# A change to a kernel

A Trainium2 kernel in Tile. Each change is traced through the code before it is run; then its result is given, and at the end why.

## The inputs

From the reference program:

~~~python
kernel_name = 'mk_recurrent_d1_jaxref_r8_8e566e'
~~~

The reference program's inputs, by name, type and shape:

~~~text
L0_attn_inputs: float32 [8, 512, 128]
L0_attn_W_qkv: float32 [128, 4096]
L0_attn_W_out: float32 [2048, 128]
L0_ffn_gate_w: float32 [128, 8]
L0_ffn_gate_b: float32 [8]
L0_ffn_w1: float32 [8, 128, 512]
L0_ffn_b1: float32 [8, 512]
L0_ffn_w2: float32 [8, 512, 128]
L0_ffn_b2: float32 [8, 128]
~~~

## The kernel

This version passes the check below. Lines that stand in the diff are not repeated here, as marked.

~~~python
# ... lines 1 to 5 stand in the diff
from concourse import mybir
# ... lines 7 to 12 stand in the diff
AX = mybir.AxisListType
PSUM = bass.MemoryType.PSUM
DRAM = bass.MemoryType.DRAM
B, S, D = 8, 512, 128
NH, HD = 32, 64
NPAIR = NH // 2
E, FF = 8, 512
NT = B * S // 128
WSC = 64.0
# ... lines 22 to 212 stand in the diff
    nc.vector.memset(zer, 0.0)
    NB = 3
# ... lines 215 to 244 stand in the diff
        if r == 1:
            t1 = wk.tile([128, 2, 2, 512], F16, tag="t1", name=f"t1_{t}", bufs=3)
            t2 = t2s[(t // 2) % NB]
            for j in range(2):
                h = slice(64 * j, 64 * j + 64)
                dma(t1[0:64, :, j, :], qh[h])
                dma(t1[64:128, :, j, :], qh[h])
            for j in range(2):
                h = slice(64 * j, 64 * j + 64)
                dma(t2[0:64, :, j, :], ql[h])
            for a in range(2):
                st["q", t - 1 + a] = (t1[:, a], t2[:, a])
# ... lines 257 to 266 stand in the diff
        kb = kbs[(t // 2) % NB]
        for j in range(2):
            h = slice(64 * j, 64 * j + 64)
            dma(ka[0:64, j, :], kh[h])
            dma(ka[64:128, j, :], kl[h])
            dma(kb[0:64, j, :], kh[h])
        for j in range(2):
            st["k", t + j] = (ka[:, j, :], kb[:, j, :])
# ... lines 275 to 281 stand in the diff
        v = st["vt"]
# ... lines 283 to 293 stand in the diff
            return []
# ... lines 295 to 305 stand in the diff
        t1, _ = st["q", t]
        ka, _ = st["k", t]
        if ("m", t) not in st:
            st["m", t] = wk.tile([128, 8], F32, tag="m", name=f"m{t}")
        m = st["m", t]
        ps = ps_ms.tile([128, 512], F32, tag="ms", name=f"mx{t}_{fill}")
        o = 0
        regs = []
        for j, i in fill:
            n = 128 * (i + 1)
            nc.tensor.matmul(ps[:, o : o + n], t1[:, j, 128 * i : 128 * i + 128], ka[:, 0:n],
                             start=True, stop=True)
            regs.append((j, i, o, n))
            o += n
        for j, i, o, n in regs:
            scr = wk.tile([128, 512], BF16, tag="scr", name=f"scr{t}_{j}_{i}")
            nc.vector.tensor_tensor_reduce(
                scr[:, 0:n], ps[:, o : o + n], tab[:, 2 * (p % 2) + j, 512 - n : 512],
                1.0, -3.0e38, ALU.add, ALU.max, m[:, 4 * j + i : 4 * j + i + 1])
    def max_pieces(t):
        if not 0 <= t < NTT:
            return []
        r = [lambda f=f: max_fill(t, f) for f in FILLS]
        def fin():
            mr = wk.tile([128, 8], F16, tag="mr", name=f"mr{t}")
            nc.vector.scalar_tensor_tensor(mr, st.pop(("m", t)), -1.0 / CM, nsq[:, t % 2, :],
                                           ALU.mult, ALU.add)
            st["mr", t] = mr
        r.append(fin)
        return r
    def mrow(t):
        if not 0 <= t < NTT:
            return
        ps = ps_ms.tile([8, 128], F16, tag="ms", name=f"mt{t}")
        nc.tensor.transpose(ps, st.pop(("mr", t)), id16)
        ms = wk.tile([8, 128], F16, tag="mT", name=f"mT{t}")
        nc.scalar.copy(ms, ps)
        dma(st["q", t][1][64:65].rearrange("o j c -> o (j c)"), ms)
    OFF = [384, 0, 1024, 896]
    def sc_mm(ps, t, j, kt, q0, n):
        t1, t2 = st["q", t]
        ka, kb = st["k", t]
        ks = slice(128 * kt, 128 * kt + 128)
        nc.tensor.matmul(ps, ka[:, ks], t1[:, j, q0 : q0 + n], start=True, stop=False)
        nc.tensor.matmul(ps, kb[:, ks], t2[:, j, q0 : q0 + n], start=False, stop=True)
    def exp(t, o, ps):
# ... lines 352 to 358 stand in the diff
        for a, kt in enumerate(kts):
            for j in range(2):
                sc_mm(ps[:, a, j, :], t, j, kt, 128 * kt, 128)
        f = ps.rearrange("p a j q -> p (a j) q")
        nc.vector.tensor_tensor(f, f, dmask.rearrange("p (o q) -> p o q", o=1).to_broadcast([128, 4, 128]),
                                ALU.min)
        if u == 0:
            o = P[:, :, 0:768].rearrange("p j (a c) -> p a j c", c=384)[:, :, :, 0:128]
        else:
            o = P[:, :, 896:1152].rearrange("p j (a c) -> p a j c", c=128)
        exp(t, o, ps)
    def sc_off(t, kt, js):
        P = st["P", t]
        n = 384 - 128 * kt
        ps = ps_sc.tile([128, len(js), n], F32, tag="sc", name=f"sco{t}_{kt}_{js[0]}")
        for a, j in enumerate(js):
            sc_mm(ps[:, a, :], t, j, kt, 128 * kt + 128, n)
        exp(t, P[:, js[0] : js[-1] + 1, OFF[kt] + 128 : OFF[kt] + 128 + n], ps)
    def presum(t):
        P = st["P", t]
        s = wk.tile([128, 2, 384], F32, tag="S", name=f"S{t}")
        a = OFF[0] + 128
        nc.gpsimd.tensor_add(s, P[:, :, a : a + 384], P[:, :, OFF[1] : OFF[1] + 384])
        nc.gpsimd.tensor_add(s[:, :, 128:384], s[:, :, 128:384], P[:, :, OFF[2] : OFF[2] + 256])
        nc.gpsimd.tensor_add(s[:, :, 256:384], s[:, :, 256:384], P[:, :, OFF[3] : OFF[3] + 128])
        st["S", t] = s
    def sc_pieces(t):
        if not 0 <= t < NTT:
            return []
        return [
            lambda: sc_diag(t, 0),
            lambda: sc_diag(t, 1),
            lambda: sc_off(t, 0, [0]),
            lambda: sc_off(t, 0, [1]),
            lambda: sc_off(t, 1, [0, 1]),
            lambda: (sc_off(t, 2, [0, 1]), presum(t)),
        ]
    def av_kt(t, kt):
        if kt == 0:
            st["av", t] = ps_av.tile([128, 512], F32, tag="av", name=f"av{t}")
        ps, P, v = st["av", t], st["P", t], st["v", t]
        n = 512 - 128 * kt
        for j in range(2):
            nc.tensor.matmul(ps[64 * j : 64 * j + 64, 128 * kt : 512], v[:, kt, :],
                             P[:, j, OFF[kt] : OFF[kt] + n], start=kt == 0, stop=kt == 3,
                             skip_group_check=True)
        if kt == 3:
            o = wk.tile([128, 512], F32, tag="O", name=f"O{t}", bufs=6)
            nc.scalar.copy(o, ps)
            st["O", t] = o
    def den(t):
        P, s = st.pop(("P", t)), st.pop(("S", t))
        ps = ps_ms.tile([128, 256], F32, tag="ms", name=f"den{t}")
        a = OFF[0]
        for j in range(2):
            nc.tensor.matmul(ps[64 * j : 64 * j + 32, 0:128], ones32, P[:, j, a : a + 128], start=True, stop=True,
                             skip_group_check=True)
        for j in range(2):
            nc.tensor.matmul(ps[64 * j : 64 * j + 32, 128:256], ones32, s[:, j, 0:128], start=True, stop=True,
                             skip_group_check=True)
# ... lines 419 to 425 stand in the diff
            r = wk.tile([128, 16], F32, tag="R", name=f"R{t}", bufs=3)
            dma(r, d[0:128:32].rearrange("p a f -> p (a f)"))
            st["R", t // 2] = r
    def av_pieces(t):
        if not 0 <= t < NTT:
            return []
        return [lambda kt=kt: av_kt(t, kt) for kt in range(4)] + [lambda: den(t)]
    def recip(g):
        if not 0 <= g < NTT // 2:
            return
        r = st.pop(("R", g))
        nc.vector.reciprocal(r, r)
        d2 = dr.tile([128, 16], F32, tag="d2", name=f"d2_{g}")
        dma(d2, r)
        rb = wk.tile([128, 2, 512], F32, tag="RB", name=f"RB{g}")
        f = d2.rearrange("(j h a b) f -> j a h (b f)", j=2, h=2, a=2)
        for j in range(2):
            for a in range(2):
                dma(rb[64 * j : 64 * j + 64, a, :].rearrange("p (h c) -> p h c", h=2),
                    f[j : j + 1, a].to_broadcast([64, 2, 256]))
        for a in range(2):
            st["RB", 2 * g + a] = rb[:, a, :]
    def normalise(t):
        if not 0 <= t < NTT:
            return
        o = st["O", t]
        nc.gpsimd.tensor_mul(o, o, st.pop(("RB", t)))
    def outproj(t):
        if not 0 <= t < NTT:
            return
        b, p = divmod(t, NPAIR)
        o = st.pop(("O", t))
        if p == 0:
# ... lines 459 to 489 stand in the diff
        for k in (("q", t), ("k", t), ("v", t - 1)):
            st.pop(k, None)
def _consts():
    f16, f32 = np.float16, np.float32
    c = np.arange(512)
    p = np.arange(128)
    tab = np.zeros((128, 4, 512), f32)
    rel = (c[None, :] - 384 - p[:, None]).astype(np.float64)
    us = [U0 * 2.0 ** (-(n + 1) / 4.0) for n in range(4)]
    for n in range(4):
        tab[:, n, :] = np.where(rel <= 0, us[n] * rel, -BIG)
    kq = p[:, None] <= p[None, :]
    dmask = np.where(kq, BIG, -BIG).astype(f32)
    kext = np.zeros((64, 2, 512), f16)
    for r in range(2):
        parts = []
        for j in range(2):
            v = us[2 * r + j] * c
            l3 = []
            for _ in range(3):
                h = v.astype(f16)
                l3.append(h)
                v = v - h.astype(np.float64)
            parts.append(l3)
        kext[0, r] = CM
        for n in range(3):
            for j in range(2):
                kext[1 + 2 * n + j, r] = parts[j][n]
    qext = np.zeros((64, 2, 512), f16)
    for n in range(3):
        for j in range(2):
            qext[1 + 2 * n + j, j] = 1.0
    nsq = np.zeros((128, 2, 8), f32)
    for r in range(2):
        for j in range(2):
# ... lines 525 to 539 stand in the diff
    for n, a in arrs:
        feed["in_" + n] = a
        args.append(nc.dram_tensor("in_" + n, a.shape, mybir.dt.from_np(a.dtype), kind="ExternalInput").ap())
    args.append(nc.dram_tensor("out_0", (B, S, D), F32, kind="ExternalOutput").ap())
    with tile.TileContext(nc) as tc:
        moe_attention(tc, *args)
    r = run_bass_kernel_spmd(nc, [feed], core_ids=[0])
    return r.results[0]["out_0"]
~~~

## The check

Each version is built for the chip and then run in the instruction-level simulator with its race detector on. The run must end, and the outputs must be finite and agree with the reference within bounds. A version can fail by a data race, a semaphore race, a deadlock, NaN or inf, wrong values, a read of memory that it has not written, or a refusal by the build. The simulator fills memory that was never written with NaN and refuses most reads of bytes that still belong to an earlier tile. Tile gives a tile its slot at its first write; tiles of one tag take their slots in the order in which the code first writes them, while other ready work may be reordered; a deadlock over slots is found when the kernel is built.

## Change 1, to the kernel above

~~~diff
--- before.py
+++ after.py
@@ -1,5 +1,6 @@
 import math
 from contextlib import ExitStack
+import ml_dtypes
 import numpy as np
 import concourse.bass as bass
 import concourse.tile as tile
@@ -7,6 +8,7 @@
 from concourse._compat import with_exitstack
 F32 = mybir.dt.float32
 F16 = mybir.dt.float16
+I32 = mybir.dt.int32
 BF16 = mybir.dt.bfloat16
 AF = mybir.ActivationFunctionType
 ALU = mybir.AluOpType
@@ -22,191 +24,122 @@
 U0 = 16.0
 CM = 16384.0
 BIG = 1.0e30
+TS = 256
+NTL = (2 * B * S + E * (TS - 1)) // TS
+NSLOT = NTL * TS
+NTH = B * S // TS
+SUB = TS // 128
 @with_exitstack
 def moe_attention(
     ctx: ExitStack,
     tc: tile.TileContext,
     x_d, wqkv_d, wout_d, gw_d, gb_d, w1_d, b1_d, w2_d, b2_d,
-    id_d, tab_d, dmask_d, kext_d, qext_d, nsq_d, iota_d,
+    id_d, tab_d, dmask_d, kext_d, qext_d, nsq_d, iota_d, up_d, thr_d, tau_d, par_d,
     out_d,
 ):
     nc = tc.nc
     cp = ctx.enter_context(tc.tile_pool(name="const", bufs=1))
-    def const(shape, dt, name):
-        return cp.tile(shape, dt, tag=name, name=name)
-    xf = x_d.rearrange("b (i p) d -> p (b i) d", p=128)
-    of = out_d.rearrange("b (i p) d -> p b i d", p=128)
-    ident = const([128, 128], F32, "ident")
-    nc.sync.dma_start(ident, id_d)
-    xTh = const([128, B * S], F16, "xTh")
-    xTl = const([128, B * S], F16, "xTl")
-    g_all = const([128, NT, D], F32, "g_all")
-    wqh = const([128, 4096], F16, "wqh")
-    wql = const([128, 4096], F16, "wql")
-    with tc.tile_pool(name="m1", bufs=1) as m1, tc.tile_pool(name="m2", bufs=2) as m2, \
-            tc.tile_pool(name="m3", bufs=3) as m3, \
-            tc.tile_pool(name="mps", bufs=4, space=PSUM) as mps, \
-            tc.tile_pool(name="mpo", bufs=2, space=PSUM) as mpo:
-        x_all = m1.tile([128, NT, D], F32, tag="x_all", name="x_all")
-        for c in range(8):
-            nc.sync.dma_start(x_all[:, 4 * c : 4 * c + 4, :], xf[:, 4 * c : 4 * c + 4, :])
-        gw = m1.tile([128, E], F32, tag="gw", name="gw")
-        nc.sync.dma_start(gw, gw_d)
-        gb = m1.tile([128, E], F32, tag="gb", name="gb")
-        nc.sync.dma_start(gb, gb_d.rearrange("(o e) -> o e", o=1).to_broadcast([128, E]))
-        iota = m1.tile([128, NT, E], F32, tag="iota", name="iota")
-        nc.sync.dma_start(iota, iota_d)
-        b1T = m1.tile([128, E, 4], F32, tag="b1T", name="b1T")
-        nc.sync.dma_start(b1T, b1_d.rearrange("e p c -> p e c"))
-        b2f = m1.tile([1, E, D], F32, tag="b2f", name="b2f")
-        nc.sync.dma_start(b2f, b2_d.rearrange("(o e) d -> o e d", o=1))
-        w1h = m1.tile([128, E, FF], F16, tag="w1h", name="w1h")
-        w1l = m1.tile([128, E, FF], F16, tag="w1l", name="w1l")
-        w2h = m1.tile([128, E, 4, D], F16, tag="w2h", name="w2h")
-        w2l = m1.tile([128, E, 4, D], F16, tag="w2l", name="w2l")
-        def load_split(h, l, src, nm):
-            st = m2.tile([128, 512], F32, tag="wst", name=nm, bufs=4)
-            nc.sync.dma_start(st, src)
-            nc.scalar.activation(h, st, AF.Copy, scale=WSC)
-            nc.vector.scalar_tensor_tensor(l, st, WSC, h, ALU.mult, ALU.subtract)
-        mv = m1.tile([128, NT, 2], F32, tag="mv", name="mv")
-        for n in range(NT):
-            st6 = m3.tile([128, 6], F32, tag="st6", name=f"st6_{n}")
-            nc.vector.bn_stats(st6, x_all[:, n, :])
-            nc.vector.bn_aggr(mv[:, n, :], st6)
-        eps = m1.tile([128, 1], F32, tag="eps", name="eps")
-        nc.vector.memset(eps, 1e-5)
-        rstd = m1.tile([128, NT], F32, tag="rstd", name="rstd")
-        nc.scalar.activation(rstd, mv[:, :, 1], AF.Sqrt, bias=eps)
-        nc.vector.reciprocal(rstd, rstd)
-        gwh = m1.tile([128, E], F16, tag="gwh", name="gwh")
-        gwl = m1.tile([128, E], F16, tag="gwl", name="gwl")
-        nc.vector.tensor_scalar(gwh, gw, WSC, None, ALU.mult)
-        nc.vector.scalar_tensor_tensor(gwl, gw, WSC, gwh, ALU.mult, ALU.subtract)
-        lg = m1.tile([128, NT, E], F32, tag="lg", name="lg")
-        for b in range(B):
-            pt = mps.tile([128, 512], F32, tag="mp", name=f"pt{b}")
-            for i in range(4):
-                n = 4 * b + i
-                xn = m3.tile([128, D], F32, tag="xn", name=f"xn{n}")
-                nc.vector.tensor_scalar(xn, x_all[:, n, :], mv[:, n, 0:1], rstd[:, n : n + 1],
-                                        ALU.subtract, ALU.mult)
-                nc.tensor.transpose(pt[:, 128 * i : 128 * i + 128], xn, ident)
-            c = slice(512 * b, 512 * b + 512)
-            nc.scalar.activation(xTh[:, c], pt, AF.Copy)
-            nc.vector.tensor_tensor(xTl[:, c], pt, xTh[:, c], ALU.subtract)
-            pg = mpo.tile([128, 4, E], F32, tag="po", name=f"pg{b}")
-            for i in range(4):
-                t = slice(512 * b + 128 * i, 512 * b + 128 * i + 128)
-                nc.tensor.matmul(pg[:, i, :], xTh[:, t], gwh, start=True, stop=False)
-                nc.tensor.matmul(pg[:, i, :], xTh[:, t], gwl, start=False, stop=False)
-                nc.tensor.matmul(pg[:, i, :], xTl[:, t], gwh, start=False, stop=True)
-            nc.vector.scalar_tensor_tensor(
-                lg[:, 4 * b : 4 * b + 4, :], pg, 1.0 / WSC,
-                gb.rearrange("p (o e) -> p o e", o=1).to_broadcast([128, 4, E]),
-                ALU.mult, ALU.add)
-            e = b
-            load_split(w1h[:, e, :], w1l[:, e, :], w1_d[e], f"w1s{e}")
-            load_split(w2h[:, e], w2l[:, e],
-                       w2_d[e].rearrange("(c p) d -> p c d", p=128), f"w2s{e}")
-        def m1t(nm, w=E):
-            return m1.tile([128, NT, w], F32, tag=nm, name=nm)
-        def bc(a):
-            return a.to_broadcast([128, NT, E])
-        mx = [m1t("mx0", 1), m1t("mx1", 1)]
-        oh = [m1t("oh0"), m1t("oh1")]
-        cand, idx = m1t("cand"), m1t("idx", 1)
-        cur = lg
-        for r in range(2):
-            nc.vector.tensor_reduce(mx[r], cur, AX.X, ALU.max)
-            nc.vector.tensor_tensor(cand, cur, bc(mx[r]), ALU.not_equal)
-            nc.vector.scalar_tensor_tensor(cand, cand, 8.0, iota, ALU.mult, ALU.add)
-            nc.vector.tensor_reduce(idx, cand, AX.X, ALU.min)
-            nc.vector.tensor_tensor(oh[r], iota, bc(idx), ALU.is_equal)
-            if r == 0:
-                cur = m1t("cur")
-                nc.vector.scalar_tensor_tensor(cur, oh[0], -BIG, lg, ALU.mult, ALU.add)
-        e2 = m1t("e2", 1)
-        nc.vector.tensor_sub(e2, mx[1], mx[0])
-        nc.scalar.activation(e2, e2, AF.Exp)
-        wt1 = m1t("wt1", 1)
-        nc.vector.tensor_scalar(wt1, e2, 1.0, None, ALU.add)
-        nc.vector.reciprocal(wt1, wt1)
-        nc.vector.tensor_mul(e2, e2, wt1)
-        comb = m1t("comb")
-        nc.vector.tensor_tensor(oh[0], oh[0], bc(wt1), ALU.mult)
-        nc.vector.tensor_tensor(oh[1], oh[1], bc(e2), ALU.mult)
-        nc.vector.tensor_add(comb, oh[0], oh[1])
-        b2h = m1.tile([1, E, D], F16, tag="b2h", name="b2h")
-        b2l = m1.tile([1, E, D], F16, tag="b2l", name="b2l")
-        nc.vector.tensor_scalar(b2h, b2f, WSC, None, ALU.mult)
-        nc.vector.scalar_tensor_tensor(b2l, b2f, WSC, b2h, ALU.mult, ALU.subtract)
-        one1 = m1.tile([1, 128], F16, tag="one1", name="one1")
-        nc.vector.memset(one1, 1.0)
-        nc.vector.tensor_scalar(comb, comb, 1.0 / WSC, None, ALU.mult)
-        def layer1(b, e):
-            c = slice(512 * b, 512 * b + 512)
-            hh = m2.tile([128, 4, 512], F16, tag="hh", name=f"hh{b}_{e}")
-            hl = m2.tile([128, 4, 512], F16, tag="hl", name=f"hl{b}_{e}")
-            for f in range(4):
-                fs = slice(128 * f, 128 * f + 128)
-                ph = mps.tile([128, 512], F32, tag="mp", name=f"ph{b}_{e}_{f}")
-                nc.tensor.matmul(ph, w1h[:, e, fs], xTh[:, c], start=True, stop=False)
-                nc.tensor.matmul(ph, w1h[:, e, fs], xTl[:, c], start=False, stop=False)
-                nc.tensor.matmul(ph, w1l[:, e, fs], xTh[:, c], start=False, stop=True)
-                h32 = m3.tile([128, 512], F32, tag="h32", name=f"h32{b}_{e}_{f}")
-                nc.scalar.activation(h32, ph, AF.Gelu, bias=b1T[:, e, f : f + 1], scale=1.0 / WSC)
-                nc.gpsimd.tensor_copy(hh[:, f, :], h32)
-                nc.vector.tensor_sub(hl[:, f, :], h32, hh[:, f, :])
-            return hh, hl
-        def layer2(b, e, hh, hl):
-            po = mpo.tile([128, 4, D], F32, tag="po", name=f"po{b}_{e}")
-            for i in range(4):
-                t = slice(128 * i, 128 * i + 128)
-                nc.tensor.matmul(po[:, i, :], one1, b2h[:, e, :], start=True, stop=False)
-                nc.tensor.matmul(po[:, i, :], one1, b2l[:, e, :], start=False, stop=False)
-                for f in range(4):
-                    nc.tensor.matmul(po[:, i, :], hh[:, f, t], w2h[:, e, f, :], start=False, stop=False)
-                    nc.tensor.matmul(po[:, i, :], hh[:, f, t], w2l[:, e, f, :], start=False, stop=False)
-                    nc.tensor.matmul(po[:, i, :], hl[:, f, t], w2h[:, e, f, :], start=False, stop=f == 3)
-            for i in range(4):
-                n = 4 * b + i
-                if e == 0:
-                    nc.vector.tensor_scalar(g_all[:, n, :], po[:, i, :], comb[:, n, e : e + 1], None, ALU.mult)
-                else:
-                    nc.vector.scalar_tensor_tensor(g_all[:, n, :], po[:, i, :], comb[:, n, e : e + 1],
-                                                   g_all[:, n, :], ALU.mult, ALU.add)
-        pend = None
-        for b in range(B):
-            for e in range(E):
-                r = layer1(b, e)
-                if pend is not None:
-                    layer2(*pend)
-                pend = (b, e, *r)
-                if b == 1:
-                    load_split(wqh[:, 512 * e : 512 * e + 512], wql[:, 512 * e : 512 * e + 512],
-                               wqkv_d[:, 512 * e : 512 * e + 512], f"wqs{e}")
-        layer2(*pend)
-        for b in range(B):
-            nc.scalar.activation(g_all[:, 4 * b : 4 * b + 4, :], g_all[:, 4 * b : 4 * b + 4, :], AF.Silu)
-    ap = ctx.enter_context(tc.tile_pool(name="ap", bufs=1))
     wk = ctx.enter_context(tc.tile_pool(name="wk", bufs=2))
     dr = ctx.enter_context(tc.tile_pool(name="dr", bufs=4, space=DRAM))
+    dc = ctx.enter_context(tc.tile_pool(name="dc", bufs=1, space=DRAM))
     ps_sc = ctx.enter_context(tc.tile_pool(name="ps_sc", bufs=3, space=PSUM))
     ps_ms = ctx.enter_context(tc.tile_pool(name="ps_ms", bufs=3, space=PSUM))
     ps_av = ctx.enter_context(tc.tile_pool(name="ps_av", bufs=1, space=PSUM))
     ps_out = ctx.enter_context(tc.tile_pool(name="ps_out", bufs=1, space=PSUM))
+    def dma(o, i):
+        nc.sync.dma_start(o, i)
     def acon(shape, dt, name, src=None):
-        t = ap.tile(shape, dt, tag=name, name=name)
+        t = cp.tile(shape, dt, tag=name, name=name)
         if src is not None:
-            nc.sync.dma_start(t, src)
+            dma(t, src)
         return t
-    tab = acon([128, 4, 512], F32, "tab", tab_d)
+    NTT = B * NPAIR
+    st = {}
+    xf = x_d.rearrange("b (i p) d -> p (b i) d", p=128)
+    of = out_d.rearrange("b (i p) d -> p b i d", p=128)
+    def load_x(b):
+        t = wk.tile([128, 4, D], F32, tag="xg", name=f"x{b}")
+        dma(t, xf[:, 4 * b : 4 * b + 4, :])
+        return t
+    x0 = load_x(0)
+    ident = acon([128, 128], F32, "ident", id_d)
+    wqh = acon([128, 4096], F16, "wqh")
+    wql = acon([128, 4096], F16, "wql")
+    def wst(src, nm):
+        t = wk.tile([128, 512], F32, tag="wst", name=nm)
+        dma(t, src)
+        return t
+    def split(h, l, t):
+        nc.scalar.activation(h, t, AF.Copy, scale=WSC)
+        nc.vector.scalar_tensor_tensor(l, t, WSC, h, ALU.mult, ALU.subtract)
+    def w_chunk(c):
+        cs = slice(512 * c, 512 * c + 512)
+        split(wqh[:, cs], wql[:, cs], wst(wqkv_d[:, cs], f"wq{c}"))
+    w_first = [(c, wst(wqkv_d[:, 512 * c : 512 * c + 512], f"wq{c}")) for c in (4, 0)]
+    gw = acon([128, E], F32, "gw", gw_d)
+    gb = acon([128, E], F32, "gb", gb_d.rearrange("(o e) -> o e", o=1).to_broadcast([128, E]))
+    id16 = acon([128, 128], F16, "id16")
+    nc.vector.tensor_copy(id16, ident)
+    eps = acon([128, 1], F32, "eps")
+    nc.vector.memset(eps, 1e-5)
+    mv = acon([128, NT, 2], F32, "mv")
+    rstd = acon([128, NT], F32, "rstd")
+    lg = acon([128, NT, E], F32, "lg")
+    xts = {}
+    xn_dr = dc.tile([B, 128, 4, 2 * D], F16, tag="xn_dr", name="xn_dr")
+    gwh = acon([128, E], F16, "gwh")
+    gwl = acon([128, E], F16, "gwl")
+    def stats(b, x):
+        for i in range(4):
+            n = 4 * b + i
+            s6 = wk.tile([128, 6], F32, tag="s6", name=f"s6_{n}")
+            nc.vector.bn_stats(s6, x[:, i, :])
+            nc.vector.bn_aggr(mv[:, n, :], s6)
+    def rst(n0, n1):
+        nc.scalar.activation(rstd[:, n0:n1], mv[:, n0:n1, 1], AF.Sqrt, bias=eps)
+        nc.vector.reciprocal(rstd[:, n0:n1], rstd[:, n0:n1])
+    def x_t(b, xr, tag):
+        ps = ps_ms.tile([128, 2, 512], F16, tag="ms", name=f"p{tag}{b}")
+        for a in range(2):
+            for i in range(4):
+                nc.tensor.transpose(ps[:, a, 128 * i : 128 * i + 128], xr[:, i, D * a : D * a + D], id16)
+        xt = wk.tile([128, 2, 512], F16, tag=tag, name=f"{tag}{b}", bufs=2 if tag == "xT" else 1)
+        nc.scalar.copy(xt, ps)
+        xts[b] = xt
+        return xt
+    def relay(b):
+        xr = wk.tile([128, 4, 2 * D], F16, tag="xr", name=f"xrr{b}", bufs=1)
+        dma(xr, xn_dr[b])
+        x_t(b, xr, "xT")
+    def ln(b, x):
+        xr = wk.tile([128, 4, 2 * D], F16, tag="xr", name=f"xr{b}", bufs=1)
+        for i in range(4):
+            n = 4 * b + i
+            nc.vector.tensor_scalar(x[:, i, :], x[:, i, :], mv[:, n, 0:1], rstd[:, n : n + 1],
+                                    ALU.subtract, ALU.mult)
+        nc.scalar.copy(xr[:, :, 0:D], x)
+        nc.vector.tensor_sub(xr[:, :, D : 2 * D], x, xr[:, :, 0:D])
+        dma(xn_dr[b], xr)
+        xt = x_t(b, xr, "xT" if b == 0 else "xTg")
+        pg = ps_ms.tile([128, 4, E], F32, tag="ms", name=f"pg{b}")
+        for i in range(4):
+            t = slice(128 * i, 128 * i + 128)
+            nc.tensor.matmul(pg[:, i, :], xt[:, 0, t], gwh, start=True, stop=False)
+            nc.tensor.matmul(pg[:, i, :], xt[:, 0, t], gwl, start=False, stop=False)
+            nc.tensor.matmul(pg[:, i, :], xt[:, 1, t], gwh, start=False, stop=True)
+        nc.vector.scalar_tensor_tensor(
+            lg[:, 4 * b : 4 * b + 4, :], pg, 1.0 / WSC,
+            gb.rearrange("p (o e) -> p o e", o=1).to_broadcast([128, 4, E]), ALU.mult, ALU.add)
+    nc.vector.tensor_scalar(gwh, gw, WSC, None, ALU.mult)
+    nc.vector.scalar_tensor_tensor(gwl, gw, WSC, gwh, ALU.mult, ALU.subtract)
+    stats(0, x0)
+    rst(0, 4)
+    ln(0, x0)
+    for c, t in w_first:
+        split(wqh[:, 512 * c : 512 * c + 512], wql[:, 512 * c : 512 * c + 512], t)
+    tab = acon([128, 4, 512], BF16, "tab", tab_d)
     dmask = acon([128, 128], F32, "dmask", dmask_d)
     nsq = acon([128, 2, 8], F32, "nsq", nsq_d)
-    wo = acon([128, NPAIR, D], F32, "wo", wout_d.rearrange("(p k) d -> k p d", k=128))
-    id16 = acon([128, 128], F16, "id16")
-    nc.vector.tensor_copy(id16, ident)
     ones32 = acon([128, 32], F32, "ones32")
     nc.vector.memset(ones32, 1.0)
     zer = acon([128, 512], F16, "zer")
@@ -215,30 +148,259 @@
     kbs, t2s = [], []
     for i in range(NB):
         kb = acon([128, 2, 512], F16, f"kb{i}")
-        nc.sync.dma_start(kb[64:128], kext_d)
+        dma(kb[64:128], kext_d)
         kbs.append(kb)
     for i in range(NB):
         t2 = acon([128, 2, 2, 512], F16, f"t2_{i}")
         for a in range(2):
-            nc.sync.dma_start(t2[64:128, a], qext_d)
+            dma(t2[64:128, a], qext_d)
         t2s.append(t2)
-    NTT = B * NPAIR
-    st = {}
-    def dma(o, i):
-        nc.sync.dma_start(o, i)
-    def proj(ps, w, c):
-        nc.tensor.matmul(ps, wqh[:, w], xTh[:, c], start=True, stop=False)
-        nc.tensor.matmul(ps, wqh[:, w], xTl[:, c], start=False, stop=False)
-        nc.tensor.matmul(ps, wql[:, w], xTh[:, c], start=False, stop=True)
+    wo = acon([128, NPAIR, D], F32, "wo", wout_d.rearrange("(p k) d -> k p d", k=128))
+    iota = acon([128, NT, E], F32, "iota", iota_d)
+    up = acon([128, 256], F16, "up", up_d)
+    thr = acon([128, NTH], F32, "thr", thr_d)
+    tau = acon([128, NTL], F32, "tau", tau_d)
+    par = acon([16, 2], F32, "par", par_d)
+    b1s = acon([8, 512], F32, "b1s", b1_d)
+    b2f = acon([16, D], F32, "b2f")
+    dma(b2f[0:8], b2_d)
+    dma(b2f[8:16], b2_d)
+    b2s = acon([16, D], F16, "b2s")
+    wd_dr = dc.tile([E, 128, 2048], F16, tag="wd", name="wd_dr")
+    xs_dr = dc.tile([NSLOT, 2 * D], F16, tag="xs", name="xs_dr")
+    ys_dr = dc.tile([NSLOT, D], F32, tag="ys", name="ys_dr")
+    def zero_fill(i):
+        v = xs_dr.rearrange("(n p) c -> p n c", p=128)
+        nt = NSLOT // 128
+        n0 = 13 * i
+        n1 = min(nt, n0 + 13)
+        if n0 < nt:
+            dma(v[:, n0:n1, :], zer[:, 0:256].rearrange("p (o c) -> p o c", o=1).to_broadcast([128, n1 - n0, 256]))
+    def w_expert(e, k):
+        t = wk.tile([128, 512], F32, tag="wst", name=f"we{e}_{k}")
+        if k == 0:
+            dma(t, w1_d[e])
+        else:
+            dma(t.rearrange("p (c d) -> p c d", c=4), w2_d[e].rearrange("(c p) d -> p c d", p=128))
+        o = wk.tile([128, 1024], F16, tag="weo", name=f"weo{e}_{k}", bufs=1)
+        split(o[:, 0:512], o[:, 512:1024], t)
+        dma(wd_dr[e][:, 1024 * k : 1024 * k + 1024], o)
+    def rt(nm, w=E, n=NT):
+        return cp.tile([128, n, w], F32, tag=nm, name=nm)
+    def bc(a):
+        return a.to_broadcast([128, NT, E])
+    wts = [rt("wt0", 1), rt("wt1", 1)]
+    slots = [cp.tile([128, NT], I32, tag=f"sl{r}", name=f"sl{r}") for r in range(2)]
+    te_i = cp.tile([1, NTL], I32, tag="te_i", name="te_i")
+    sel = cp.tile([16, NTL], F16, tag="sel", name="sel")
+    b1t = cp.tile([128, 4, NTL], F32, tag="b1t", name="b1t")
+    def route():
+        def tmp(nm, tag):
+            return wk.tile([128, NT, E], F32, tag=tag, name=nm)
+        mx = [rt("mx0", 1), rt("mx1", 1)]
+        oh = [tmp("oh0", "hh"), tmp("oh1", "hh")]
+        cand, cur2, idx = tmp("cand", "hl"), tmp("cur2", "hl"), rt("idx", 1)
+        def top(r, cur):
+            nc.vector.tensor_reduce(mx[r], cur, AX.X, ALU.max)
+            nc.vector.tensor_tensor(cand, cur, bc(mx[r]), ALU.not_equal)
+            nc.vector.scalar_tensor_tensor(cand, cand, 8.0, iota, ALU.mult, ALU.add)
+            nc.vector.tensor_reduce(idx, cand, AX.X, ALU.min)
+            nc.vector.tensor_tensor(oh[r], iota, bc(idx), ALU.is_equal)
+        top(0, lg)
+        yield
+        nc.vector.scalar_tensor_tensor(cur2, oh[0], -BIG, lg, ALU.mult, ALU.add)
+        top(1, cur2)
+        cnt = wk.tile([128, NT * E], F16, tag="cnt", name="cnt", bufs=1)
+        nc.vector.tensor_tensor(cnt, oh[0].rearrange("p n e -> p (n e)"), oh[1].rearrange("p n e -> p (n e)"), ALU.add)
+        e2 = rt("e2", 1)
+        nc.vector.tensor_sub(e2, mx[1], mx[0])
+        nc.scalar.activation(e2, e2, AF.Exp)
+        yield
+        nc.vector.tensor_scalar(wts[0], e2, 1.0, None, ALU.add)
+        nc.vector.reciprocal(wts[0], wts[0])
+        nc.vector.tensor_mul(wts[1], e2, wts[0])
+        ps = ps_ms.tile([128, 2, 256], F32, tag="ms", name="rank")
+        nc.tensor.matmul(ps[:, 0, :], up[:, 0:128], cnt, start=True, stop=True)
+        nc.tensor.matmul(ps[:, 1, :], up[:, 128:256], cnt, start=True, stop=True)
+        rank, tot = tmp("rank", "h32"), tmp("tot", "h32")
+        nc.vector.tensor_copy(rank.rearrange("p n e -> p (n e)"), ps[:, 0, :])
+        nc.vector.tensor_copy(tot.rearrange("p n e -> p (n e)"), ps[:, 1, :])
+        nc.vector.tensor_sub(rank, rank, tot)
+        yield
+        bufs_ = [tot, cand]
+        k = 1
+        while k < NT:
+            u, v = bufs_
+            nc.vector.tensor_copy(v[:, 0:k, :], u[:, 0:k, :])
+            nc.vector.tensor_add(v[:, k:NT, :], u[:, k:NT, :], u[:, 0 : NT - k, :])
+            bufs_ = [v, u]
+            k *= 2
+        incl = bufs_[0]
+        nc.vector.tensor_add(rank, rank, incl)
+        yield
+        gt = rt("gt", NTH, E)
+        nc.vector.tensor_tensor(gt, incl[:, NT - 1, :].rearrange("p (e o) -> p e o", o=1).to_broadcast([128, E, NTH]),
+                                thr.rearrange("p (o m) -> p o m", o=1).to_broadcast([128, E, NTH]), ALU.is_gt)
+        ta, tb = rt("ta", E, 1), rt("tb", E, 1)
+        te0 = rt("te0", E, 1)
+        nc.vector.tensor_reduce(te0.rearrange("p o e -> p e o"), gt, AX.X, ALU.add)
+        nc.vector.tensor_copy(ta, te0)
+        bufs_ = [ta, tb]
+        k = 1
+        while k < E:
+            u, v = bufs_
+            nc.vector.tensor_copy(v[:, :, 0:k], u[:, :, 0:k])
+            nc.vector.tensor_add(v[:, :, k:E], u[:, :, k:E], u[:, :, 0 : E - k])
+            bufs_ = [v, u]
+            k *= 2
+        ends, base = bufs_
+        nc.vector.tensor_sub(base, ends, te0)
+        nc.vector.tensor_scalar(base, base, float(TS), None, ALU.mult)
+        nc.vector.tensor_tensor(rank, rank, base.to_broadcast([128, NT, E]), ALU.add)
+        for r in range(2):
+            nc.vector.tensor_mul(oh[r], oh[r], rank)
+            nc.vector.tensor_reduce(idx, oh[r], AX.X, ALU.add)
+            nc.vector.tensor_copy(slots[r], idx.rearrange("p n o -> p (n o)"))
+        yield
+        ge = rt("ge", E - 1, NTL)
+        nc.vector.tensor_tensor(ge, tau.rearrange("p (t o) -> p t o", o=1).to_broadcast([128, NTL, E - 1]),
+                                ends[:, :, 0 : E - 1].to_broadcast([128, NTL, E - 1]), ALU.is_ge)
+        tef = rt("tef", 1, NTL)
+        nc.vector.tensor_reduce(tef, ge, AX.X, ALU.add)
+        tff = tef.rearrange("p t o -> p (t o)")
+        nc.vector.tensor_copy(te_i, tff[0:1])
+        sel32 = cp.tile([16, NTL], F32, tag="sel32", name="sel32")
+        nc.vector.tensor_scalar(sel32, tff[0:16], par[:, 0:1], None, ALU.is_equal)
+        nc.vector.tensor_copy(sel, sel32)
+        pb = ps_ms.tile([128, 4, NTL], F32, tag="ms", name="pb1")
+        for f in range(4):
+            nc.tensor.matmul(pb[:, f, :], b1s[:, 128 * f : 128 * f + 128], sel32[0:8], start=True, stop=True)
+        nc.scalar.copy(b1t, pb)
+        bh = cp.tile([16, D], F16, tag="b2h", name="b2h")
+        nc.vector.tensor_scalar(bh, b2f, WSC, None, ALU.mult)
+        nc.vector.tensor_scalar(b2f, b2f, WSC, None, ALU.mult)
+        bl = cp.tile([16, D], F32, tag="b2l", name="b2l")
+        nc.vector.scalar_tensor_tensor(bl, bh, par[:, 1:2], b2f, ALU.mult, ALU.subtract)
+        nc.vector.tensor_scalar(b2s, bl, -1.0, None, ALU.mult)
+        yield
+    def scatter(n):
+        b, i = divmod(n, 4)
+        t = wk.tile([128, 2 * D], F16, tag="xsc", name=f"xsc{n}")
+        dma(t, xn_dr[b][:, i, :])
+        for r in range(2):
+            nc.gpsimd.indirect_dma_start(
+                out=xs_dr[:, :], out_offset=bass.IndirectOffsetOnAxis(ap=slots[r][:, n : n + 1], axis=0),
+                in_=t, in_offset=None, bounds_check=NSLOT - 1, oob_is_err=False)
+            if r == 0:
+                yield
+    def moe_load(k):
+        _, vals = nc.values_load_multi_w_load_instructions(
+            te_i[0:1, k : k + 1], engines=[mybir.EngineType.SP], min_val=0, max_val=E - 1,
+            skip_runtime_bounds_check_because="a sum of seven zeros and ones")
+        w = wk.tile([128, 2048], F16, tag="mw", name=f"mw{k}")
+        dma(w, wd_dr[bass.ds(vals[0], 1)].rearrange("o p c -> (o p) c"))
+        x = wk.tile([128, SUB, 2 * D], F16, tag="mx", name=f"mx{k}")
+        dma(x, xs_dr[TS * k : TS * k + TS].rearrange("(i p) c -> p i c", p=128))
+        st["mw", k], st["mx", k] = w, x
+    def moe_tr(k):
+        x = st.pop(("mx", k))
+        ps = ps_ms.tile([128, 2, TS], F16, tag="ms", name=f"mtr{k}")
+        for a in range(2):
+            for i in range(SUB):
+                nc.tensor.transpose(ps[:, a, 128 * i : 128 * i + 128], x[:, i, D * a : D * a + D], id16)
+        t = wk.tile([128, 2, TS], F16, tag="mxT", name=f"mxT{k}")
+        nc.vector.tensor_copy(t, ps)
+        st["mxT", k] = t
+    FPB = 512 // TS
+    def moe_l1(k, g):
+        w, x = st["mw", k], st["mxT", k]
+        if g == 0:
+            st["hh", k] = wk.tile([128, 4, TS], F16, tag="hh", name=f"hh{k}")
+            st["hl", k] = wk.tile([128, 4, TS], F16, tag="hl", name=f"hl{k}")
+        hh, hl = st["hh", k], st["hl", k]
+        ps = ps_sc.tile([128, FPB, TS], F32, tag="sc", name=f"mh{k}_{g}")
+        h32 = wk.tile([128, FPB, TS], F32, tag="h32", name=f"h32{k}_{g}")
+        for a in range(FPB):
+            f = FPB * g + a
+            wh, wl = w[:, 128 * f : 128 * f + 128], w[:, 512 + 128 * f : 640 + 128 * f]
+            nc.tensor.matmul(ps[:, a, :], wh, x[:, 0, :], start=True, stop=False)
+            nc.tensor.matmul(ps[:, a, :], wh, x[:, 1, :], start=False, stop=False)
+            nc.tensor.matmul(ps[:, a, :], wl, x[:, 0, :], start=False, stop=True)
+        for a in range(FPB):
+            f = FPB * g + a
+            nc.scalar.activation(h32[:, a, :], ps[:, a, :], AF.Gelu, bias=b1t[:, f, k : k + 1], scale=1.0 / WSC)
+        fs = slice(FPB * g, FPB * g + FPB)
+        nc.gpsimd.tensor_copy(hh[:, fs, :], h32)
+        nc.vector.tensor_sub(hl[:, fs, :], h32, hh[:, fs, :])
+    def moe_l2(k):
+        w, hh, hl = st.pop(("mw", k)), st.pop(("hh", k)), st.pop(("hl", k))
+        st.pop(("mxT", k))
+        ps = ps_ms.tile([128, SUB, D], F32, tag="ms", name=f"my{k}")
+        for i in range(SUB):
+            t = slice(128 * i, 128 * i + 128)
+            nc.tensor.matmul(ps[:, i, :], sel[:, k : k + 1].to_broadcast([16, 128]), b2s, start=True, stop=False)
+            for f in range(4):
+                wh, wl = w[:, 1024 + 128 * f : 1152 + 128 * f], w[:, 1536 + 128 * f : 1664 + 128 * f]
+                nc.tensor.matmul(ps[:, i, :], hh[:, f, t], wh, start=False, stop=False)
+                nc.tensor.matmul(ps[:, i, :], hh[:, f, t], wl, start=False, stop=False)
+                nc.tensor.matmul(ps[:, i, :], hl[:, f, t], wh, start=False, stop=f == 3)
+        y = wk.tile([128, SUB, D], F32, tag="my", name=f"my{k}")
+        nc.scalar.activation(y, ps, AF.Copy, scale=1.0 / WSC)
+        dma(ys_dr[TS * k : TS * k + TS].rearrange("(i p) d -> p i d", p=128), y)
+    def moe():
+        for k in range(-2, NTL + 1):
+            if 0 <= k + 2 < NTL:
+                moe_load(k + 2)
+            if 0 <= k + 1 < NTL:
+                moe_tr(k + 1)
+            if 0 <= k < NTL:
+                for g in range(4 // FPB):
+                    moe_l1(k, g)
+            if 0 <= k - 1 < NTL:
+                moe_l2(k - 1)
+    def gather(b):
+        y = [wk.tile([128, 4, D], F32, tag=f"gy{r}", name=f"gy{b}_{r}", bufs=1) for r in range(2)]
+        for i in range(4):
+            n = 4 * b + i
+            for r in range(2):
+                nc.gpsimd.indirect_dma_start(
+                    out=y[r][:, i, :], out_offset=None, in_=ys_dr[:, :],
+                    in_offset=bass.IndirectOffsetOnAxis(ap=slots[r][:, n : n + 1], axis=0),
+                    bounds_check=NSLOT - 1, oob_is_err=False)
+                yield
+        g = wk.tile([128, 4, D], F32, tag="g", name=f"g{b}")
+        for i in range(4):
+            n = 4 * b + i
+            nc.vector.tensor_scalar(g[:, i, :], y[0][:, i, :], wts[0][:, n, :], None, ALU.mult)
+            nc.vector.scalar_tensor_tensor(g[:, i, :], y[1][:, i, :], wts[1][:, n, :], g[:, i, :], ALU.mult, ALU.add)
+        e = y[0]
+        nc.vector.tensor_scalar(e, g, -80.0, None, ALU.max)
+        nc.scalar.activation(e, e, AF.Exp, scale=-1.0)
+        yield
+        nc.vector.tensor_scalar(e, e, 1.0, None, ALU.add)
+        nc.vector.reciprocal(e, e)
+        nc.vector.tensor_mul(g, g, e)
+        st["g", b] = g
+        yield
+    def final(b):
+        s, g = st.pop(("s", b)), st.pop(("g", b))
+        x = load_x(b)
+        nc.gpsimd.tensor_mul(s, s, g)
+        nc.gpsimd.tensor_add(s, s, x)
+        dma(of[:, b], s)
+    def proj(ps, w, b):
+        nc.tensor.matmul(ps, wqh[:, w], xts[b][:, 0, :], start=True, stop=False)
+        nc.tensor.matmul(ps, wqh[:, w], xts[b][:, 1, :], start=False, stop=False)
+        nc.tensor.matmul(ps, wql[:, w], xts[b][:, 0, :], start=False, stop=True)
     def q_proj(t):
         b, p = divmod(t, NPAIR)
         r = t % 2
         ps = ps_ms.tile([128, 512], F32, tag="ms", name=f"q{t}")
-        proj(ps, slice(128 * p, 128 * p + 128), slice(512 * b, 512 * b + 512))
+        proj(ps, slice(128 * p, 128 * p + 128), b)
         sc = 2.0 ** (p // 2 - 1) / WSC
         if r == 0:
-            st["qh"] = wk.tile([128, 2, 512], F16, tag="qh", name=f"qh{t}")
-            st["ql"] = wk.tile([128, 2, 512], F16, tag="ql", name=f"ql{t}")
+            st["qh"] = wk.tile([128, 2, 512], F16, tag="qh", bufs=1, name=f"qh{t}")
+            st["ql"] = wk.tile([128, 2, 512], F16, tag="ql", bufs=1, name=f"ql{t}")
         qh, ql = st["qh"], st["ql"]
         nc.scalar.activation(qh[:, r, :], ps, AF.Copy, scale=sc)
         nc.vector.scalar_tensor_tensor(ql[:, r, :], ps, sc, qh[:, r, :], ALU.mult, ALU.subtract)
@@ -257,10 +419,10 @@
     def k_proj(t):
         b, p = divmod(t, NPAIR)
         ps = ps_ms.tile([128, 512], F32, tag="ms", name=f"k{t}")
-        proj(ps, slice(2048 + 64 * p, 2048 + 64 * p + 128), slice(512 * b, 512 * b + 512))
+        proj(ps, slice(2048 + 64 * p, 2048 + 64 * p + 128), b)
         sc = 4.0 / WSC
-        kh = wk.tile([128, 512], F16, tag="kh", name=f"kh{t}")
-        kl = wk.tile([128, 512], F16, tag="kl", name=f"kl{t}")
+        kh = wk.tile([128, 512], F16, tag="kh", bufs=1, name=f"kh{t}")
+        kl = wk.tile([128, 512], F16, tag="kl", bufs=1, name=f"kl{t}")
         nc.scalar.activation(kh, ps, AF.Copy, scale=sc)
         nc.vector.scalar_tensor_tensor(kl, ps, sc, kh, ALU.mult, ALU.subtract)
         ka = wk.tile([128, 2, 512], F16, tag="ka", name=f"ka{t}", bufs=3)
@@ -275,7 +437,7 @@
     def v_proj(t, hf):
         b, p = divmod(t, NPAIR)
         if hf == 0:
-            v = wk.tile([128, 4, 256], F32, tag="v", name=f"v{t}", bufs=3)
+            v = wk.tile([128, 4, 256], F32, tag="v", name=f"v{t}")
             for j in range(4):
                 st["v", t + j] = v[:, :, 64 * j : 64 * j + 64]
             st["vt"] = v
@@ -283,11 +445,11 @@
         w = slice(3072 + 64 * p, 3072 + 64 * p + 256)
         ps = ps_ms.tile([128, 2, 256], F32, tag="ms", name=f"v{t}_{hf}")
         for i in range(2):
-            o = 512 * b + 128 * (2 * hf + i)
+            o = 128 * (2 * hf + i)
             c = slice(o, o + 128)
-            nc.tensor.matmul(ps[:, i, :], xTh[:, c], wqh[:, w], start=True, stop=False)
-            nc.tensor.matmul(ps[:, i, :], xTh[:, c], wql[:, w], start=False, stop=False)
-            nc.tensor.matmul(ps[:, i, :], xTl[:, c], wqh[:, w], start=False, stop=True)
+            nc.tensor.matmul(ps[:, i, :], xts[b][:, 0, c], wqh[:, w], start=True, stop=False)
+            nc.tensor.matmul(ps[:, i, :], xts[b][:, 0, c], wql[:, w], start=False, stop=False)
+            nc.tensor.matmul(ps[:, i, :], xts[b][:, 1, c], wqh[:, w], start=False, stop=True)
         nc.scalar.activation(v[:, 2 * hf : 2 * hf + 2, :], ps, AF.Copy, scale=1.0 / WSC)
     def proj_pieces(t):
         if not 0 <= t < NTT:
@@ -295,11 +457,11 @@
         r = [lambda: q_proj(t)]
         if t % 2 == 1:
             r.append(lambda: k_proj(t - 1))
-        elif t % 4 == 0:
-            r.append(lambda: v_proj(t, 0))
-        else:
-            r.append(lambda: v_proj(t - 2, 1))
         return r
+    def v_pieces(t):
+        if not 0 <= t < NTT or t % 2:
+            return []
+        return [lambda: v_proj(t, 0)] if t % 4 == 0 else [lambda: v_proj(t - 2, 1)]
     FILLS = [[(0, 3)], [(1, 3)], [(0, 0), (0, 2)], [(1, 0), (1, 2)], [(0, 1), (1, 1)]]
     def max_fill(t, fill):
         p = t % NPAIR
@@ -352,7 +514,7 @@
         nc.scalar.activation(o, ps, AF.Exp, scale=1.0 / (U0 * 2.0 ** ((t % NPAIR) // 2)))
     def sc_diag(t, u):
         if u == 0:
-            st["P", t] = wk.tile([128, 2, 1280], F32, tag="P", name=f"P{t}", bufs=3)
+            st["P", t] = wk.tile([128, 2, 1280], F32, tag="P", name=f"P{t}")
         P = st["P", t]
         ps = ps_sc.tile([128, 2, 2, 128], F32, tag="sc", name=f"scd{t}_{u}")
         kts = [1, 0] if u == 0 else [3, 2]
@@ -419,7 +581,7 @@
             nc.tensor.matmul(ps[64 * j + 32 : 64 * j + 64, :], ones32, s[:, j, 128:384], start=True, stop=True,
                              skip_group_check=True)
         if t % 2 == 0:
-            st["D"] = wk.tile([128, 2, 256], F32, tag="D", name=f"D{t}")
+            st["D"] = wk.tile([128, 2, 256], F32, tag="D", name=f"D{t}", bufs=1)
         d = st["D"]
         nc.scalar.copy(d[:, t % 2, :], ps)
         if t % 2 == 1:
@@ -459,31 +621,68 @@
             ps = ps_out.tile([128, 4, D], F32, tag="out", name=f"out{b}")
             nc.tensor.matmul(ps, zer[:, 0:128], zer, start=True, stop=False, skip_group_check=True)
             st["out"] = ps
-            xg = wk.tile([128, 4, D], F32, tag="xg", name=f"xg{b}")
-            dma(xg, xf[:, 4 * b : 4 * b + 4, :])
-            st["xg"] = xg
         ps = st["out"]
         for i in range(4):
             nc.tensor.matmul(ps[:, i, :], o[:, 128 * i : 128 * i + 128], wo[:, p, :], start=False,
                              stop=p == NPAIR - 1, skip_group_check=True)
         if p == NPAIR - 1:
-            y = wk.tile([128, 4, D], F32, tag="y", name=f"y{b}")
-            nc.vector.tensor_mul(y, ps, g_all[:, 4 * b : 4 * b + 4, :])
-            nc.vector.tensor_add(y, y, st["xg"])
-            dma(of[:, b], y)
-    ORDER = "SMSQSMASAMSQASAMAMM"
+            s = wk.tile([128, 4, D], F32, tag="s", name=f"s{b}", bufs=4)
+            nc.scalar.copy(s, ps)
+            st["s", b] = s
+    ORDER = "SMSQSMASAMSQASVMAMM"
+    side = {}
+    def at(t, f):
+        side.setdefault(t, []).append(f)
+    for t, c in ((-4, 6), (-3, 1), (-1, 2), (0, 5), (1, 7), (3, 3)):
+        at(t, lambda c=c: w_chunk(c))
+    for b in range(1, B):
+        at(b - 5, lambda b=b: stats(b, load_x(b)))
+    at(4, lambda: rst(4, NT))
+    for b in range(1, B):
+        at(4 + b, lambda b=b: ln(b, load_x(b)))
+    for b in range(1, B):
+        at(16 * b - 6, lambda b=b: relay(b))
+    for i in range(8):
+        at(5 + i, lambda i=i: zero_fill(i))
+    T_R = 12
+    r_it = route()
+    for i in range(6):
+        at(T_R + i, lambda: next(r_it))
+    for e in range(E):
+        for k in range(2):
+            at(T_R + 4 + 2 * e + k, lambda e=e, k=k: w_expert(e, k))
+    T_S = T_R + 6
+    for n in range(NT):
+        s_it = scatter(n)
+        at(T_S + n, lambda it=s_it: next(it, None))
+        at(T_S + n, lambda it=s_it: next(it, None))
+    T_M = T_S + NT + 1
+    at(T_M, moe)
+    fin_at = {}
+    for b in range(B):
+        g_it = gather(b)
+        t0 = max(T_M + 1 + 5 * b, 16 * b + 12)
+        for i in range(5):
+            at(t0 + i, lambda it=g_it: next(it, None))
+            at(t0 + i, lambda it=g_it: next(it, None))
+        fin_at[b] = max(t0 + 5, 16 * b + 15 + 6)
+    for b in range(B):
+        at(fin_at[b], lambda b=b: final(b))
     for t in range(-5, NTT + 6):
         mrow(t + 1)
         if t % 2 == 1:
             recip((t - 3) // 2)
         normalise(t - 4)
-        s_, m_, a_, q_ = sc_pieces(t), max_pieces(t + 2), av_pieces(t - 1), proj_pieces(t + 5)
+        x_ = side.get(t, [])
+        s_, m_, a_, q_, v_ = sc_pieces(t), max_pieces(t + 2), av_pieces(t - 1), proj_pieces(t + 5), v_pieces(t + 3)
         def pop(l):
             if l:
                 l.pop(0)()
-        for c in ORDER:
-            pop({"S": s_, "M": m_, "A": a_, "Q": q_}[c])
-        for l in (s_, m_, a_, q_):
+        for n, c in enumerate(ORDER):
+            pop({"S": s_, "M": m_, "A": a_, "Q": q_, "V": v_}[c])
+            if n in (4, 12):
+                pop(x_)
+        for l in (s_, m_, a_, q_, v_, x_):
             while l:
                 pop(l)
         outproj(t - 5)
@@ -525,15 +724,23 @@
             for i in range(4):
                 nsq[:, r, 4 * j + i] = -us[2 * r + j] * (128 * i + p) / CM
     iota = np.broadcast_to(np.arange(E, dtype=f32), (128, NT, E)).copy()
-    return [("id", np.eye(128, dtype=f32)), ("tab", tab), ("dmask", dmask), ("kext", kext),
-            ("qext", qext), ("nsq", nsq), ("iota", iota)]
+    up = np.zeros((128, 256), f16)
+    up[:, 0:128] = p[:, None] < p[None, :]
+    up[:, 128:256] = 1.0
+    thr = np.broadcast_to(TS * np.arange(NTH, dtype=f32), (128, NTH)).copy()
+    tau = np.broadcast_to(np.arange(NTL, dtype=f32), (128, NTL)).copy()
+    par = np.zeros((16, 2), f32)
+    par[:, 0] = np.arange(16) % 8
+    par[8:, 1] = 1.0
+    return [("id", np.eye(128, dtype=f32)), ("tab", tab.astype(ml_dtypes.bfloat16)), ("dmask", dmask), ("kext", kext),
+            ("qext", qext), ("nsq", nsq), ("iota", iota),
+            ("up", up), ("thr", thr), ("tau", tau), ("par", par)]
 def kernel(**inputs):
     import concourse.bacc as bacc
     from concourse.bass_utils import run_bass_kernel_spmd
     names = ["attn_inputs", "attn_W_qkv", "attn_W_out", "ffn_gate_w", "ffn_gate_b",
              "ffn_w1", "ffn_b1", "ffn_w2", "ffn_b2"]
     arrs = [(n, np.ascontiguousarray(inputs["L0_" + n])) for n in names]
-    arrs[6] = ("ffn_b1", np.ascontiguousarray(arrs[6][1].reshape(E, 4, 128).transpose(0, 2, 1)))
     arrs += _consts()
     nc = bacc.Bacc("TRN2", target_bir_lowering=False, num_devices=1)
     feed, args = {}, []
~~~

### Trace

1. The diff, in order.
   - Imports and constants: `ml_dtypes`, `I32`; `TS=256`, `NTL=(8192+2040)//256=39`, `NSLOT=9984`, `NTH=16`, `SUB=2`.
   - The dense MoE block and its pools go. LayerNorm becomes `stats`/`rst`/`ln`/`relay` through DRAM `xn_dr`. `tab` becomes BF16.
   - New constants, DRAM tiles `wd_dr`, `xs_dr`, `ys_dr`, and `zero_fill`, `w_expert`, `route`, `scatter`, `moe_*`, `gather`, `final`.
   - Projections read `xts[b]`; qh, ql, kh, kl, D get `bufs=1`; v and P get two; v leaves `proj_pieces`.
   - The output is parked in `s` (4 bufs). A `side` schedule is added. Host constants are added, and b1 is no longer transposed.

2. PSUM. Pools 3+3+1+1 give eight banks. `mh` [2,256] F32 is 2048 bytes, the `x_t` tile [2,512] F16 is 2048, `rank` 2048, `pb1` 4·39·4=624, `my` 1024. Each fits one bank. In these tiles the accumulation groups run one after another, each from `start=True` to its stop, and a later start clears only bits, as the Trainium skill's PSUM page states. Closed.

3. SBUF per partition, 32-byte padding.
   - cp: ident 512, wqh+wql 16384, gw+gb 64, id16 256, eps 32, mv 256, rstd 128, lg 1024, gwh+gwl 64, tab 4096, dmask 512, nsq 64, ones32 128, zer 1024, kb 6144, t2 12288, wo 8192, iota 1024, up 512, thr 64, tau 160, par 32, b1s 2048, b2f 512, b2s 256, wts+slots 512, te_i 160, sel 96, b1t 640, mx+idx+e2 512, gt 512, ta/tb/te0 96, ge 1120, tef+sel32 320, b2h+b2l 768. Sum 60512.
   - wk: xg 4096, wst 4096, s6 64, xT 4096, xTg 2048, xr 2048, weo 2048, hh/hl/h32 12288, cnt 512, xsc 1024, mw 8192, mx/mxT/my 6144, gy 4096, g 4096, qh+ql 4096, t1 12288, kh+kl 2048, ka 6144, v 8192, m+mr 128, scr 2048, mT 512, P 20480, S 6144, O 12288, D 2048, R 192, RB 8192, s 8192. Sum 147840.
   - Total 208352 against about 212,800. It fits with about 4,500 left.

4. Is each weight chunk split before use? Chunks 4 and 0 come first. `q_proj(4)` (chunk 1) is at loop -1, split at -3; q 8 at 3, split at -1; q 12 at 7, split at 3. `k_proj(8)` (chunk 5) is at 4, split at 0. `v_proj(0,0)` is at -3, chunk 6 at -4; v 8 is at 5, chunk 7 at 1. All are ahead.

5. Is `xts[b]` right? `ln(b)` for b=1..7 runs at 5..11 and sets it to the single-buffer xTg. `relay(1)` at 10 follows `ln(1)` at 5 and precedes `q_proj(16)` at 11; `relay(7)` at 106 precedes 107. xT has two slots: b=0 is last read by `v_proj(12,1)` at 11, and b=2 writes at 26. Fine.

6. Shrunk buffers. P(t) first writes at loop t; `den(t-2)` ran at t-1. v(8) writes at 5, and the last reader of v(0), av of pair 3, is at 4. D and qh finish their DMAs at the odd step before the next even write.

7. Routing. `up[:,0:128]` is 1 for p<q, so the matmul gives an exclusive prefix. `rank -= tot` precedes the scan that overwrites tot. Five passes starting [tot,cand] end in cand, inclusive; rank becomes the exclusive global rank. The expert scan takes three passes and ends in tb, so `ends, base = tb, ta`; base = (ends−te0)·256. Most tiles: the sum of ceilings is at most 39. A count of 4096 gives 16 with thr 0..3840. Slots are below 9984 and exact in fp32. The six `next` calls meet exactly six yields; `lg` is complete at 11 and route starts at 12.

8. Bias. sel32 rows 0..7 select the expert; `b1s` [8,512] gives b1[e,128f+p], matching the untransposed host array. b2s rows 0..7 become −(0−64·b2), rows 8..15 become b2f−bh, the residue. `sel` matches index mod 8. The stationary broadcast has step 0, inside the skill's fast-load range.

9. Unwritten DRAM? `zero_fill` covers 78 blocks in six chunks of 13, by loop 10. Scatters run 18..49 through `xs_dr[:, :]`, ordered on that tile. Experts' weights are stored at 16..31. `moe` is at 51 and writes all 39 ys tiles; gathers begin at 52. Tail tiles hold zeros and te at most 7, so they stay finite. Token slots are distinct, so no duplicate scatter index arises.

10. Can `mw` with two slots deadlock? Iteration k loads k+2, yet `moe_l2(k)` comes in iteration k+1. mw(k+2) must wait for l2(k). l2(k) needs my(k), which follows mtr(k+2) in tag ms, which needs mx(k+2), whose DMA is written after the blocked mw DMA. mx(k+2) takes a different tag, and its slot was freed by tr(k), traced in iteration k-1. That DMA is ready and may pass the blocked one. mh(k+1) needs mw(k+1), which needs l2(k-1), earlier. No tag order closes a cycle. Register lifetime for 39 loaded expert ids cannot be counted from the printed lines; a builder refusal there stays only possible.

11. Output path. Gather yields 8+1+1=10, with ten `next` calls. Starts are 52,57,62,67,76,92,108,124; finals 57,62,67,72,85,101,117,133; the loop includes 133, and outproj(127) is at 132. s(4) writes at 84, after final(0). g and gy are reused after their readers. Clamping at −80 keeps exp(80) finite and silu correct.

12. BF16 `tab` alters only the row shift: error about 16 at most before the division by 16, about one at most in the exponent, and a common shift cancels between numerator and `den`. Its large-negative case still loses the max. Operand dtypes suit VectorE.

13. Weighing: the riskiest new access is the mw prefetch deeper than its slots, closed by the independent `dma(x, xs_dr[...])` that can go ahead. Next are the SBUF total and the dynamic read `wd_dr[bass.ds(vals[0], 1)]`. No certain fault was found, so a pass is forecast, with a slot deadlock or a build refusal as the remaining risk.

Verdict before the run: it passes the check (chance of passing: 73 in 100).

### Result

The version passed the check.

## Why change 1 passed

A near version deadlocked:

~~~text
DeadlockException: Deadlock detected!
Tile out1_3850 (needed by I-3851, InstMatmult from kernel.py::622) is waiting for a slot of tag 'out' of pool 'ps_out' (bufs=1); all of that tag's slots are held by out0_1291.
Tile xTg2_1367 (needed by I-1368, InstTensorCopy from kernel.py::107) is waiting for a slot of tag 'xTg' of pool 'wk' (bufs=1); all of that tag's slots are held by xTg1_1198.
Tile P7_1485 (needed by I-1496, InstActivation from kernel.py::514) is waiting for a slot of tag 'P' of pool 'wk' (bufs=2); all of that tag's slots are held by P5_1139, P6_1303.
[cut]
~~~

From that version to this one:

~~~diff
--- before.py
+++ after.py
@@ -642,5 +642,5 @@
         at(4 + b, lambda b=b: ln(b, load_x(b)))
     for b in range(1, B):
-        at(16 * b - 3 if b == 1 else 16 * b - 6, lambda b=b: relay(b))
+        at(16 * b - 6, lambda b=b: relay(b))
     for i in range(8):
         at(5 + i, lambda i=i: zero_fill(i))
~~~

The easiest break is the single-buffer `xTg` tile. `ln(b)` for b=1..7 runs at side steps 5..11 and leaves `xts[b]` pointing at it. Tile frees a slot only after every reader of the old tile, and tiles of one tag are first written in code order.

Here `relay(1)` runs at 16·1−6=10 and rebinds `xts[1]` to an `xT` tile refilled from `xn_dr`. `q_proj(16)` is called at loop 11, so it reads that copy. The only readers of xTg1 are then the gate matmuls inside `ln(1)`, and `ln(2)` at step 6 gets the slot.

The near version ran `relay(1)` at 13. `q_proj(16)` at 11 still found xTg1 in `xts[1]`. Its PSUM tile has tag `ms`, and `pg2` of `ln(2)` must be written first under that tag. `pg2` needs xTg2, xTg2 needs xTg1 free, and xTg1 waits for `q_proj(16)`: a cycle. The message names the middle link, xTg2_1367 waiting while xTg1_1198 holds the slot. The waits of out1_3850 and P7_1485 are likely consequences. The deciding rule is slot release plus tag order, from the stated Tile rules and the code, confirmed by the message. Batches 2 to 7 already had `16 * b - 6`.

On a chip. No chip run of this version is shown, and a pass in the simulator leaves that open.

The trace in hindsight. The forecast was right. Step 5 decided it: it has `ln(b)` at 5..11 on the single buffer and `relay(1)` at 10 ahead of `q_proj(16)` at 11. It treats this as choosing the right data and never says that a later relay would keep xTg1 alive past `ln(2)`. Step 13 ranks the `mw` prefetch as riskiest instead.

Recounted: 60512+147840=208352 bytes, about 4,500 below about 212,800; six yields in `route`, ten in `gather`; finals 57 to 133.

The pass settles the SBUF fit, the slot order of `mw` and `mx`, and the register doubt left open in step 10. The independent DMA in step 10 rests on the stated freedom to reorder ready work.

To carry over. When a tile in a single-slot tag is stored in a dictionary and later replaced by a reloaded copy, find the first later call that looks it up and check that the replacement is traced before it. A reader that keeps the old tile alive can close a cycle through another tag's write order.
